# A change to a kernel

A Trainium2 kernel in Tile. Each change is traced through the code before it is run; then its result is given, and at the end why.

## The inputs

From the reference program:

~~~python
kernel_name = 'mk_macaron_d2_jaxref_r8_8c9dd1'
~~~

The reference program's inputs, by name, type and shape:

~~~text
L0_attn_x: float32 [4, 512, 128]
L0_attn_W_qkv: float32 [128, 3072]
L0_attn_RF: float32 [16, 64, 64]
L0_attn_W_out: float32 [1024, 128]
L0_attn_b_out: float32 [128]
L0_ffn_w_gate: float32 [16, 128]
L0_ffn_w1_e: float32 [16, 64, 128]
L0_ffn_w3_e: float32 [16, 64, 128]
L0_ffn_w2_e: float32 [16, 128, 64]
L0_ffn_w1_s: float32 [128, 128]
L0_ffn_w3_s: float32 [128, 128]
L0_ffn_w2_s: float32 [128, 128]
L1_attn_w_qkv: float32 [128, 3072]
L1_attn_w_o: float32 [1024, 128]
L1_attn_log_p: float32 [16, 1, 1]
L1_attn_log_a: float32 [16, 1, 1]
L1_attn_w1: float32 [32, 32]
L1_attn_b1: float32 [32]
L1_attn_w2: float32 [32, 16]
L1_attn_b2: float32 [16]
L1_ffn_Wg: float32 [128, 512]
L1_ffn_bg: float32 [512]
L1_ffn_Wu: float32 [128, 512]
L1_ffn_bu: float32 [512]
L1_ffn_Wd: float32 [512, 128]
L1_ffn_bd: float32 [128]
L1_ffn_Wq: float32 [128, 512]
L1_ffn_keys: float32 [4, 64, 2, 64]
L1_ffn_down_embed: float32 [512, 128]
L1_ffn_up_embed: float32 [512, 128]
~~~

## The kernel

This version passes the check below. Parts that the changes do not touch are left out, as marked.

~~~python
from contextlib import ExitStack
import numpy as np
import concourse.bass as bass
import concourse.tile as tile
from concourse import mybir
from concourse._compat import with_exitstack
from concourse.masks import make_identity
FP = mybir.dt.float32
AF = mybir.ActivationFunctionType
ALU = mybir.AluOpType
AX = mybir.AxisListType
PSUM = bass.MemoryType.PSUM
DRAM = bass.MemoryType.DRAM
P = 128
NB, SEQ, DIM = 4, 512, 128
NT = NB * SEQ // P
BT = SEQ // P
H, DH = 16, 64
NHP = H // 2
EPS_LN = 1e-5
NE, FE = 16, 64
NG = 4
NCH = NE * FE // P
PH, NK, TK, NX = 4, 64, 8, 512
NXC = NX // P
NEAR, NFAR = TK * NK, TK * TK
ALL = NEAR + NFAR
GQ = 8
XTOP = SEQ - GQ
RW = 640
KW = XTOP + P
GW = XTOP + 20
TW = XTOP + 72
ORDERED = {getattr(mybir.EngineType, e) for e in ("PE", "DVE", "Activation", "Pool")}
MASKED = -1.0e30
LOWEST = -3.0e38
TAKEN = -2.9e38
def bc(ap, axis, n):
    shape = list(ap.shape)
    shape.insert(axis, n)
    return ap.unsqueeze(axis).to_broadcast(shape)
def rows(q):
    a = q % 4 * 2 * H + q // 4
    return slice(a, a + 2 * H - 1, 2)
class Route:
    def __init__(u, net, i, sb, ps, tag, spare=False):
        u.net, u.nc, u.i, u.sb, u.ps, u.tag, u.spare = net, net.nc, i, sb, ps, tag, spare
    def best(u):
        nc, sb = u.nc, u.sb
        u.top8 = sb.tile([P, 2, PH, TK], FP, tag="best", name="best")
        for h in range(PH):
            nc.vector.max(u.top8[:, 1, h, :], u.sim[:, 1, h, :])
            nc.vector.max(u.top8[:, 0, h, :], u.sim[:, 0, h, TK:])
    def near(u):
        nc, sb = u.nc, u.sb
        u.al = sb.tile([P, PH, NEAR + 2 * NFAR], FP, tag="al", name="al")
        for h in range(PH):
            nc.gpsimd.tensor_tensor(
                u.al[:, h, :NEAR].rearrange("p (i j) -> p i j", j=NK),
                bc(u.sim[:, 0, h, :TK], 2, NK),
                bc(u.sim[:, 1, h], 1, TK),
                ALU.add,
            )
    def far(u):
        nc = u.nc
        for k, x in enumerate((u.top8[:, 0], u.sim[:, 0, :, :TK])):
            at = NEAR + k * NFAR
            nc.gpsimd.tensor_tensor(
                u.al[:, :, at : at + NFAR].rearrange("p h (i j) -> p h i j", j=TK),
                bc(x, 3, TK),
                bc(u.top8[:, 1], 2, TK),
                ALU.add,
            )
    def tops(u, *heads):
        if not heads[0]:
            u.top = u.sb.tile([P, PH, TK], FP, tag="top", name="top")
        for h in heads:
            u.nc.vector.max(u.top[:, h, :], u.al[:, h, NEAR:])
        if heads[-1] == PH - 1:
            u.least = u.sb.tile([P, PH], FP, tag="least", name="least")
            u.nc.vector.tensor_scalar(u.least, u.top[:, :, 0], -1.0, None, ALU.mult)
    def replace(u, *heads):
        if not heads[0]:
            u.rep = u.sb.tile([P, PH, ALL], FP, tag="rep", name="rep", bufs=1 if u.spare else 2)
        for h in heads:
            u.nc.vector.match_replace(
                u.rep[:, h, :], u.top[:, h, :], u.al[:, h, :ALL], LOWEST
            )
    def take(u, half):
        for h in (2 * half, 2 * half + 1):
            u.tops(h)
            u.replace(h)
    def norm8(u):
        nc, sb = u.nc, u.sb
        ex = sb.tile([P, PH, TK], FP, tag="ex", name="ex")
        u.z = sb.tile([P, PH], FP, tag="z", name="z")
# ... lines 97 to 105 left out
    def shift(u):
        nc = u.nc
        nc.vector.tensor_tensor(u.z, u.least, u.z, ALU.subtract)
    def exps(u):
        nc = u.nc
        if u.spare:
            u.wt = u.al[:, :, :ALL]
        else:
            u.wt = u.sb.tile([P, PH, ALL], FP, tag="wt", name="wt")
        for h in range(PH):
            nc.scalar.activation(
                u.wt[:, h, :], u.al[:, h, :ALL], AF.Exp, bias=u.z[:, h : h + 1]
            )
    def select(u):
        u.nc.vector.scalar_tensor_tensor(u.wt, u.rep, TAKEN, u.wt, ALU.is_lt, ALU.mult)
    def heads(u):
        nc, sb = u.nc, u.sb
        nc.gpsimd.tensor_tensor(u.wt[:, 0:2], u.wt[:, 0:2], u.wt[:, 2:4], ALU.add)
        u.ws = sb.tile([P, ALL + 1], FP, tag="ws", name="ws", bufs=1 if u.spare else 2)
        nc.gpsimd.tensor_tensor(u.ws[:, :ALL], u.wt[:, 0], u.wt[:, 1], ALU.add)
        x = u.net.xs[u.i]
        nc.gpsimd.tensor_tensor(x, x, u.net.bd, ALU.add)
    def last(u):
        nc = u.nc
        ws = u.ws
        nc.vector.tensor_reduce(
            ws[:, ALL : ALL + 1], ws[:, NEAR - 1 : ALL], AX.X, ALU.add
        )
        nc.vector.tensor_copy(ws[:, NEAR - 1 : NEAR], ws[:, ALL : ALL + 1])
    def turn(u):
        nc, ps = u.nc, u.ps
        u.pw = ps.tile([P, NXC, P], FP, tag=u.tag, name="pw")
        for c in range(NXC):
            nc.tensor.transpose(u.pw[:, c, :], u.ws[:, c * P : (c + 1) * P], u.net.ident)
        u.po = ps.tile([P, DIM], FP, tag=u.tag, name="po")
# ... lines 141 to 148 left out
    def weigh(u):
        nc, sb = u.nc, u.sb
        u.cT = sb.tile([P, NXC, P], FP, tag="cT", name="cT", bufs=1 if u.spare else 2)
        nc.vector.tensor_tensor(u.cT, u.pw, u.sP, ALU.mult)
    def finish(u):
        nc = u.nc
        for c in range(NXC):
            nc.tensor.matmul(
                u.po, u.cT[:, c, :], u.net.up[:, c, :], start=False, stop=(c == NXC - 1)
            )
    def add(u):
        u.net.residual(u.i, u.po, 0.5)
class Net:
    def __init__(self, ctx, tc, t):
        self.tc, self.nc, self.t = tc, tc.nc, t
        nc = self.nc
        const = ctx.enter_context(tc.tile_pool(name="const", bufs=1, reuse_waits="tile"))
        self.const = const
        self.xs, self.pinned = [], False
        self.tokens()
        self.ident = const.tile([P, P], FP, tag="ident", name="ident")
        make_identity(nc, self.ident)
        self.nhalf = const.tile([P, BT], FP, tag="nhalf", name="nhalf")
        nc.vector.memset(self.nhalf, -0.5)
    def tokens(self):
        x_tok = self.t["x"].flatten_outer_dims()
        for i in range(NT):
            xi = self.const.tile([P, DIM], FP, tag=f"x{i}", name=f"x{i}")
            eng = self.nc.sync if i % 2 else self.nc.scalar
            eng.dma_start(xi, x_tok[i * P : (i + 1) * P, :])
            self.xs.append(xi)
    def load(self, pool, name, shape, src, eng=None):
        w = pool.tile(shape, FP, tag=name, name=name)
        ins = (eng or self.nc.sync).dma_start(w, src)
        if self.pinned:
            self.tc.keep_in_program_order(ins)
        return w
    def evac(self, k, out, in_):
        if k % 2:
            self.nc.vector.tensor_copy(out, in_)
        else:
            self.nc.scalar.copy(out, in_)
    def norm_T(self, blk, sb, ps, ps_tag, keep=None):
        return self.norm_T_apply(blk, sb, ps, ps_tag, self.norm_T_stats(blk, sb), keep)
    def norm_T_stats(self, blk, sb):
        nc = self.nc
        st = sb.tile([P, BT, 6], FP, tag="ln_st", name="ln_st")
        mv = sb.tile([P, BT, 2], FP, tag="ln_mv", name="ln_mv")
        for i in range(BT):
            nc.vector.bn_stats(st[:, i, :], self.xs[blk * BT + i])
            nc.vector.bn_aggr(mv[:, i, :], st[:, i, :])
        ve = sb.tile([P, BT], FP, tag="ln_ve", name="ln_ve")
        nc.gpsimd.tensor_scalar(ve, mv[:, :, 1], EPS_LN, None, ALU.add)
        rs = sb.tile([P, BT], FP, tag="ln_rs", name="ln_rs")
        nc.gpsimd.tensor_tensor(rs, ve, self.nhalf, ALU.pow)
        return mv, rs
    def norm_T_apply(self, blk, sb, ps, ps_tag, stats, keep=None, bufs=2):
        nc = self.nc
        mv, rs = stats
        pt = ps.tile([P, SEQ], FP, tag=ps_tag, name="ln_pt")
        for i in range(BT):
            if keep is None:
                xn = sb.tile([P, DIM], FP, tag="ln_xn", name="ln_xn")
# ... lines 212 to 217 left out
        xT = sb.tile([P, SEQ], FP, tag="ln_xT", name="ln_xT", bufs=bufs)
        nc.scalar.copy(xT, pt)
        return xT
    def norm_stats(self, i, sb):
        nc = self.nc
        st = sb.tile([P, 6], FP, tag="lt_st", name="lt_st")
        mv = sb.tile([P, 2], FP, tag="lt_mv", name="lt_mv")
        nc.vector.bn_stats(st, self.xs[i])
        nc.vector.bn_aggr(mv, st)
        rs = sb.tile([P, 1], FP, tag="lt_rs", name="lt_rs")
        nc.gpsimd.tensor_scalar(rs, mv[:, 1:2], EPS_LN, None, ALU.add)
        nc.gpsimd.tensor_tensor(rs, rs, self.nhalf[:, 0:1], ALU.pow)
        return mv, rs
    def norm_apply(self, i, sb, stats):
        mv, rs = stats
        xn = sb.tile([P, DIM], FP, tag="lt_xn", name="lt_xn")
        self.nc.vector.tensor_scalar(xn, self.xs[i], mv[:, 0:1], rs, ALU.subtract, ALU.mult)
        return xn
    def norm_turn(self, xn, sb, ps, tag="mm", bufs=2):
        pt = ps.tile([P, P], FP, tag=tag, name="lt_pt")
        self.nc.tensor.transpose(pt, xn, self.ident)
        xT = sb.tile([P, P], FP, tag="lt_xT", name="lt_xT", bufs=bufs)
        self.nc.scalar.copy(xT, pt)
        return xT
    def spread(self, sb, sd, parts):
        nc = self.nc
        d = sd.tile([NE, SEQ], FP, tag="rows", name="rows")
        for a, rows in parts:
            nc.sync.dma_start(d[rows, :], a)
        w = sb.tile([P, NE // 2, SEQ], FP, tag="spread", name="spread")
        for o in range(2):
            at = d[o::2, :]
            at = bass.AP(at.tensor, at.offset, [[0, DH], *at.ap])
            nc.sync.dma_start(w[o * DH : (o + 1) * DH], at)
        return w
    def residual(self, i, psum, scale):
        self.nc.vector.scalar_tensor_tensor(self.xs[i], psum, scale, self.xs[i], ALU.mult, ALU.add)
    def moe_weights(self, pool):
        t = self.t
        self.wg0 = self.load(pool, "wg0", [P, NE], t["w_gateT"])
        self.w1 = self.load(pool, "w1", [P, NE * FE + P], t["w1T"])
        self.w3 = self.load(pool, "w3", [P, NE * FE + P], t["w3T"], self.nc.scalar)
        self.w2 = self.load(
            pool, "w2", [P, NCH + 1, DIM], t["w2T"].rearrange("(c p) h -> p c h", p=P)
        )
        self.tri = self.load(pool, "tri", [P, NE, NE], t["tri"].partition_broadcast(P))
    def moe(self, between=None):
        nc, tc = self.nc, self.tc
        with (
            tc.tile_pool(name="m_sb", bufs=2, reuse_waits="tile") as sb,
            tc.tile_pool(name="m_d", bufs=2, space=DRAM) as sd,
            tc.tile_pool(name="m_ps", bufs=5, space=PSUM, reuse_waits="tile") as ps,
            tc.tile_pool(name="m_ps1", bufs=1, space=PSUM, reuse_waits="tile") as ps1,
            tc.tile_pool(name="m_po", bufs=2, space=PSUM, reuse_waits="tile") as pso,
        ):
            def gate(blk):
                xT = self.norm_T(blk, sb, ps, "mm")
                pl = ps1.tile([P, BT, NE], FP, tag="gate", name="pl")
# ... lines 276 to 279 left out
                s = sb.tile([P, BT, NE], FP, tag="s", name="s")
                nc.scalar.activation(s, pl, AF.Sigmoid)
                s4 = s.rearrange("p t (g k) -> p (t g) k", k=NE // NG)
                hi = sb.tile([P, BT * NG, 2], FP, tag="hi", name="hi")
                lo = sb.tile([P, BT * NG, 2], FP, tag="lo", name="lo")
                nc.vector.tensor_tensor(hi, s4[:, :, 0:4:2], s4[:, :, 1:4:2], ALU.max)
                nc.vector.tensor_tensor(lo, s4[:, :, 0:4:2], s4[:, :, 1:4:2], ALU.min)
                m1 = sb.tile([P, BT * NG], FP, tag="m1", name="m1")
                m2 = sb.tile([P, BT * NG], FP, tag="m2", name="m2")
                m3 = sb.tile([P, BT * NG], FP, tag="m3", name="m3")
# ... lines 290 to 293 left out
                gs = sb.tile([P, BT, NG], FP, tag="gs", name="gs")
                nc.vector.tensor_tensor(gs.rearrange("p t g -> p (t g)"), m1, m2, ALU.add)
                def rank(v, n, tag):
                    gt = sb.tile([P, BT, n, n], FP, tag=f"gt{tag}", name="gt", bufs=1)
                    eq = sb.tile([P, BT, n, n], FP, tag=f"eq{tag}", name="eq", bufs=1)
                    other, own = bc(v, 2, n), bc(v, 3, n)
                    tri = bc(self.tri[:, :n, :n], 1, BT)
                    nc.vector.tensor_tensor(eq, other, own, ALU.is_equal)
                    nc.gpsimd.tensor_tensor(eq, eq, tri, ALU.mult)
                    nc.vector.tensor_tensor(gt, other, own, ALU.is_gt)
                    nc.gpsimd.tensor_tensor(gt, gt, eq, ALU.add)
                    r = sb.tile([P, BT, n], FP, tag=f"rk{tag}", name="rk")
                    nc.vector.tensor_reduce(r, gt, AX.X, ALU.add)
                    return r
                ok = rank(gs, NG, "g")
                nc.vector.tensor_scalar(ok, ok, 1.5, None, ALU.is_lt)
                mk = sb.tile([P, BT, NE], FP, tag="mk", name="mk")
# ... lines 311 to 316 left out
                w = sb.tile([P, BT, NE], FP, tag="wsel", name="w")
# ... lines 318 to 325 left out
                ws = sb.tile([P, BT], FP, tag="ws", name="ws")
# ... lines 327 to 330 left out
                pc = ps1.tile([NE, SEQ], FP, tag="gate", name="pcT")
                for i in range(BT):
                    nc.tensor.transpose(pc[:, i * P : (i + 1) * P], w[:, i, :], self.ident)
                cT = sb.tile([NE, SEQ], FP, tag="cT", name="cT")
                nc.vector.tensor_copy(cT, pc)
                return xT, self.spread(sb, sd, [(cT, slice(0, NE))])
            def experts(blk, xT, cw):
                hT = sb.tile([P, NCH + 1, SEQ], FP, tag="hT", name="hT")
                for c in range(NCH + 1):
                    pg = ps.tile([P, SEQ], FP, tag="mm", name="pg")
                    nc.tensor.matmul(pg, self.w1[:, c * P : (c + 1) * P], xT, start=True, stop=True)
                    pu = ps.tile([P, SEQ], FP, tag="mm", name="pu")
                    nc.tensor.matmul(pu, self.w3[:, c * P : (c + 1) * P], xT, start=True, stop=True)
                    g = sb.tile([P, SEQ], FP, tag="g", name="g", bufs=4)
# ... lines 345 to 350 left out
                for i in range(BT):
                    po = pso.tile([P, DIM], FP, tag="po", name="po")
# ... lines 353 to 367 left out
    def linear_loads(self, pool):
        t = self.t
        self.wqkT = self.load(
            pool, "wqkT", [P, 2 * NHP, DIM], t["W_qkT"].rearrange("(c p) i -> p c i", p=P)
        )
        self.rf = self.load(pool, "rf", [P, NHP, DH], t["RFp"])
        self.wvT = self.load(pool, "wvT", [P, NHP, DIM], t["W_vT"].rearrange("(c p) i -> p c i", p=P))
        self.wout = self.load(
            pool, "wout", [P, NHP, DIM], t["W_out"].rearrange("(c p) o -> p c o", p=P)
        )
    def linear_fold(self, pool):
        nc, tc = self.nc, self.tc
        self.wf = wf = pool.tile([P, 2, H * DH], FP, tag="wf", name="wf")
        self.wvo = wvo = pool.tile([P, NHP, 2, DIM], FP, tag="wvo", name="wvo")
        self.bout = self.load(pool, "bout", [P, DIM], self.t["b_out"].partition_broadcast(P))
        self.tiny = pool.tile([P, 1], FP, tag="tiny", name="tiny")
        nc.vector.memset(self.tiny, 1e-6)
        with tc.tile_pool(name="af_ps", bufs=4, space=PSUM, reuse_waits="tile") as ps:
            for s in range(2):
                for odd in range(2):
                    r = slice(odd * DH, (odd + 1) * DH)
                    pf = ps.tile([P, NHP, DH], FP, tag="pf", name="pf")
# ... lines 390 to 399 left out
                    pw = ps.tile([P, NHP // 2, DIM], FP, tag="pf", name="pw")
# ... lines 401 to 406 left out
    def linear_attn(self):
        nc, tc, wf = self.nc, self.tc, self.wf
        with (
            tc.tile_pool(name="a_w", bufs=1, reuse_waits="tile") as wp,
            tc.tile_pool(name="a_sb", bufs=2, reuse_waits="tile") as sb,
            tc.tile_pool(name="a_d", bufs=2, space=DRAM) as sd,
            tc.tile_pool(name="a_ps", bufs=5, space=PSUM, reuse_waits="tile") as ps,
            tc.tile_pool(name="a_po", bufs=3, space=PSUM, reuse_waits="tile") as pso,
        ):
            kbs = []
            for j in range(2):
                kb = wp.tile([P, NHP, 32], FP, tag=f"kb{j}", name=f"kb{j}")
                nc.gpsimd.memset(kb, 0.0)
                kbs.append(kb)
            def features(b):
                xn = sb.tile([P, BT, DIM + 1], FP, tag="xn", name="xn")
# ... lines 423 to 427 left out
                phk = sb.tile([P, BT, H * DH], FP, tag="phk", name="phk", bufs=1)
                for i in range(BT):
                    for half in range(2):
                        cols = slice(half * SEQ, (half + 1) * SEQ)
                        pk = ps.tile([P, SEQ], FP, tag="mm", name="pk")
# ... lines 433 to 439 left out
                phq = sb.tile([P, NHP, SEQ], FP, tag="phq", name="phq")
                for c in range(NHP):
                    pq = ps.tile([P, SEQ], FP, tag="mm", name="pq")
# ... lines 443 to 447 left out
                U = sb.tile([P, NHP, DIM + 1], FP, tag="U", name="U")
                c0 = 0
                for k, n in enumerate((3, 3, 2)):
                    pu = pso.tile([P, n, DIM + 1], FP, tag="po", name="pu")
# ... lines 452 to 469 left out
                pd = pso.tile([P, SEQ], FP, tag="po", name="pd")
# ... lines 471 to 481 left out
                rd = sb.tile([P, SEQ], FP, tag="rd", name="rd")
# ... lines 483 to 490 left out
            def output(b, phq, U, rn):
                UT = sb.tile([P, NHP, P], FP, tag="UT", name="UT", bufs=1)
                M = sb.tile([P, NHP, DIM], FP, tag="M", name="M")
                for half in range(2):
                    cs = range(half * 4, half * 4 + 4)
                    pt = ps.tile([P, 4, P], FP, tag="mm", name="pt")
# ... lines 497 to 499 left out
                    pm = ps.tile([P, 4, DIM], FP, tag="mm", name="pm")
# ... lines 501 to 515 left out
                for i in range(BT):
                    py = pso.tile([P, DIM], FP, tag="po", name="py")
# ... lines 518 to 530 left out
    def peer_weights(self, pool, soon):
        t, nc = self.t, self.nc
        D = NX
# ... lines 534 to 542 left out
        self.wsim = pool.tile([P, 2 * PH * NK], FP, tag="wsim", name="wsim")
        self.wqT = self.load(soon, "wqT", [P, PH, DIM], t["WqT"].rearrange("(c p) i -> p c i", p=P))
        self.kT = self.load(soon, "keysT", [P, PH, NK], t["keysT"])
    def peer_fold(self):
        nc, tc = self.nc, self.tc
        with tc.tile_pool(name="pf_ps", bufs=1, space=PSUM, reuse_waits="tile") as ps:
            for odd in range(2):
                r = slice(odd * NK, (odd + 1) * NK)
                pm = ps.tile([P, PH, NK], FP, tag=f"pm{odd}", name="pm")
                for k in range(PH):
                    nc.tensor.matmul(
                        pm[:, k, :], self.wqT[r, k, :], self.kT[r, k, :], start=True, stop=True
                    )
                dst = self.wsim.rearrange("p (k o n) -> p k o n", o=2, n=NK)
                nc.vector.tensor_copy(dst[:, :, odd, :], pm)
    def peer(self, then):
        nc, tc = self.nc, self.tc
        with (
            tc.tile_pool(name="p_sb", bufs=2, reuse_waits="tile") as sb,
            tc.tile_pool(name="p_ps", bufs=4, space=PSUM, reuse_waits="tile") as ps,
            tc.manual_schedule(engines=ORDERED),
        ):
            blocks = {}
            class Block:
                def __init__(u, blk):
                    u.blk, u.sims = blk, []
                    u.stats = self.norm_T_stats(blk, sb)
                def norm(u):
                    u.xT = self.norm_T_apply(u.blk, sb, ps, "mm", u.stats, bufs=1)
                    u.hT = sb.tile([P, NXC, SEQ], FP, tag="hT", name="hT")
                    u.sP = sb.tile([P, NXC, SEQ], FP, tag="sP", name="sP")
                def quarter(u, c):
                    pq = ps.tile([P, 2 * PH * NK], FP, tag="mm", name="psim")
# ... lines 576 to 578 left out
                    sim = sb.tile([P, 2, PH, NK], FP, tag="sim", name="sim", bufs=4)
# ... lines 580 to 582 left out
                    pg = ps.tile([P, SEQ], FP, tag="mm", name="pg")
                    nc.tensor.matmul(pg, self.wg[:, cols], u.xT, start=True, stop=True)
                    pd = ps.tile([P, SEQ], FP, tag="mm", name="pd")
                    nc.tensor.matmul(pd, self.downT[:, cols], u.xT, start=True, stop=True)
                    pu = ps.tile([P, SEQ], FP, tag="mm", name="pu")
                    nc.tensor.matmul(pu, self.wu[:, cols], u.xT, start=True, stop=True)
                    g = sb.tile([P, SEQ], FP, tag="g", name="g")
# ... lines 590 to 601 left out
            for i in range(-3, NT + 3):
# ... lines 603 to 625 left out
                a.best()
                e.add()
                f.stats(i - 1)
                a.near()
# ... lines 630 to 643 left out
                f.values_in(i - 2)
                if part == 1 and 0 < blk + 1 < NB:
                    blocks[blk + 1] = Block(blk + 1)
                if part == BT - 1 and 0 < blk + 1 < NB:
                    blocks[blk + 1].norm()
                d.last()
    def attn_weights(self, pool, first):
        t, nc = self.t, self.nc
        self.aw = self.load(first, "aw", [P, 3 * H * DH], t["a_w_qkv"])
        self.awo = self.load(pool, "awo", [P, NHP, DIM], t["a_w_o"].rearrange("(c p) o -> p c o", p=P))
        self.cos = self.load(first, "cos", [P, SEQ], t["cosT"])
        self.sin = self.load(first, "sin", [P, SEQ], t["sinT"])
        H2 = 2 * H
        self.w1s = pool.tile([P, H2], FP, tag="w1s", name="w1s")
        self.b1 = pool.tile([P, 1], FP, tag="b1", name="b1")
# ... lines 659 to 662 left out
        self.w2b = pool.tile([P, H, 2], FP, tag="w2b", name="w2b")
# ... lines 664 to 666 left out
    def distances(self, pool, sb, sd, keep):
        nc, t = self.nc, self.t
        self.kz = pool.tile([P, KW], FP, tag="kz", name="kz")
        R = RW // P * H
        lp = sb.tile([R, 2], FP, tag="lp", name="lp")
        b2 = sb.tile([R, 1], FP, tag="b2", name="b2")
# ... lines 673 to 675 left out
        def log1p(out, y, n, tag):
            u = sb.tile([R, n], FP, tag=f"u{tag}", name="u")
            d = sb.tile([R, n], FP, tag=f"d{tag}", name="d")
            nc.vector.tensor_scalar(u, y, 1.0, None, ALU.add)
            nc.vector.tensor_scalar(d, u, -1.0, 1e-30, ALU.add, ALU.max)
            nc.vector.reciprocal(d, d)
            nc.vector.tensor_tensor(d, d, y, ALU.mult)
            nc.scalar.activation(u, u, AF.Ln)
            nc.vector.tensor_tensor(out, u, d, ALU.mult)
        ab = sb.tile([R, 2], FP, tag="ab", name="ab")
        nc.vector.tensor_scalar(ab, lp, -1.0, None, ALU.mult)
        nc.vector.tensor_tensor(ab, ab, lp, ALU.min)
        nc.scalar.activation(ab, ab, AF.Exp)
        sp = sb.tile([R, 2], FP, tag="sp", name="sp")
        log1p(sp, ab, 2, "s")
        pos = sb.tile([R, 2], FP, tag="pos", name="pos")
        nc.vector.tensor_scalar_max(pos, lp, 0.0)
        nc.vector.tensor_tensor(sp, sp, pos, ALU.add)
        nc.vector.tensor_scalar(y, y, sp[:, 1:2], None, ALU.mult)
        r = sb.tile([R, P], FP, tag="r", name="r")
        log1p(r, y, P, "r")
        nc.vector.tensor_scalar(r, r, sp[:, 0:1], -1.0, ALU.mult, ALU.mult)
        r2 = sb.tile([R, P], FP, tag="r2", name="r2")
        nc.vector.tensor_scalar(r2, r, b2, None, ALU.add)
        nc.gpsimd.memset(r2[SEQ // P * H :, :], MASKED)
        rows1 = sd.tile([H, RW], FP, tag="rows1", name="rows1")
        rows2 = sd.tile([H, RW], FP, tag="rows2", name="rows2")
# ... lines 703 to 707 left out
        self.near = keep.tile([4, H, TW], FP, tag="near", name="near")
        for q in range(4):
            nc.sync.dma_start(self.near[q], rows1[:, 3 - q : 3 - q + TW])
    def peer_and_scores(self, sd):
        nc, tc = self.nc, self.tc
        with (
            tc.tile_pool(name="q_1", bufs=1, reuse_waits="tile") as s1,
            tc.tile_pool(name="q_sb", bufs=2, reuse_waits="tile") as sb,
            tc.tile_pool(name="q_s", bufs=4, reuse_waits="tile") as ss,
            tc.tile_pool(name="q_ps2", bufs=2, space=PSUM, reuse_waits="tile") as ps2,
        ):
            kT = {}
            class Tile:
                def __init__(u, n):
                    u.n, (u.b, u.ib) = n, divmod(n, BT)
                    u.J = (u.ib + 1) * P
                    u.stats = self.norm_stats(n, sb)
                def norm(u):
                    u.xn = self.norm_apply(u.n, sb, u.stats)
                def turned(u, ps):
                    u.xT = self.norm_turn(u.xn, sb, ps)
                def rotate(u, s, ps):
                    if not s:
                        dst = u.q = s1.tile([P, 4, 2, P], FP, tag="q", name="q")
                    else:
                        if not u.ib:
                            kT[u.b] = s1.tile([P, 4, 2, SEQ], FP, tag="k", name="k")
# ... lines 735 to 738 left out
                    for i in range(2):
                        p = ps.tile([P, 2, 2, P], FP, tag="mm", name="p")
# ... lines 741 to 749 left out
                        t1 = ss.tile([P, 2, 2, P], FP, tag="t1", name="t1", bufs=2)
                        t2 = ss.tile([P, 2, 2, P], FP, tag="t2", name="t2", bufs=2)
                        flat = [x.rearrange("p t a i -> p (t a) i") for x in (t1, t2, p)]
                        nc.vector.tensor_tensor(flat[0], flat[2], cos, ALU.mult)
                        nc.vector.tensor_tensor(flat[1], flat[2], sin, ALU.mult)
                        u.ts.append((t1, t2))
                def rotated(u, s):
                    for i, (t1, t2) in enumerate(u.ts):
                        to = u.dst[:, 2 * i : 2 * i + 2]
                        nc.gpsimd.tensor_tensor(to[:, :, 0], t1[:, :, 0], t2[:, :, 1], ALU.subtract)
                        nc.gpsimd.tensor_tensor(to[:, :, 1], t1[:, :, 1], t2[:, :, 0], ALU.add)
                def values_in(u, ps):
                    v = ss.tile([P, H * DH], FP, tag="st", name="v")
                    for half in range(2):
                        pv = ps.tile([P, SEQ], FP, tag="mm", name="pv")
                        w = slice((4 + half) * SEQ, (5 + half) * SEQ)
                        nc.tensor.matmul(pv, u.xT, self.aw[:, w], start=True, stop=True)
                        nc.scalar.copy(v[:, half * SEQ : (half + 1) * SEQ], pv)
                    u.v = sd.tile([P, H * DH], FP, tag="V", name="V")
                    nc.sync.dma_start(u.v, v)
                def scores(u, t):
                    J = u.J
                    if not t:
                        u.S = sd.tile([P, H, SEQ], FP, tag="S", name="S")
                    u.pq = pq = [ps2.tile([P, 2, SEQ], FP, tag="two", name="pq") for _ in range(2)]
# ... lines 775 to 785 left out
                def copies(u, t):
                    J = u.J
                    for o in range(2):
                        st = ss.tile([P, 2, SEQ], FP, tag="st", name="st")
                        x = u.pq[o][:, :, :J]
                        nc.scalar.mul(st[:, :, :J], x, DH**-0.5)
                        h = 4 * t + 2 * o
                        nc.sync.dma_start(u.S[:, h : h + 2, :J], st[:, :, :J])
            self.tiles = []
            class Then:
                def __init__(u, ps):
                    u.ps = ps
                def stats(u, n):
                    if 0 <= n < NT:
                        self.tiles.append(Tile(n))
                def norm(u, n):
                    if 0 <= n < NT:
                        self.tiles[n].norm()
                def turned(u, n):
                    if 0 <= n < NT:
                        self.tiles[n].turned(u.ps)
                def rotate(u, n, s):
                    if 0 <= n < NT:
                        self.tiles[n].rotate(s, u.ps)
                def rotated(u, n, s):
                    if 0 <= n < NT:
                        self.tiles[n].rotated(s)
                def scores(u, n, t):
                    if 0 <= n < NT:
                        self.tiles[n].scores(t)
                def copies(u, n, t):
                    if 0 <= n < NT:
                        self.tiles[n].copies(t)
                def values_in(u, n):
                    if 0 <= n < NT:
                        self.tiles[n].values_in(u.ps)
            self.peer(Then)
    def attn(self, out):
        nc, tc = self.nc, self.tc
        with (
            tc.tile_pool(name="t_1", bufs=1, reuse_waits="tile") as s1,
            tc.tile_pool(name="t_sb", bufs=2, reuse_waits="tile") as sb,
            tc.tile_pool(name="t_f", bufs=10, reuse_waits="tile") as sf,
            tc.tile_pool(name="t_e", bufs=2, reuse_waits="tile") as se,
            tc.tile_pool(name="t_d", bufs=4, space=DRAM) as sd,
            tc.tile_pool(name="t_ph", bufs=1, space=PSUM, reuse_waits="tile") as psh,
            tc.tile_pool(name="t_ps", bufs=4, space=PSUM, reuse_waits="tile") as ps,
            tc.manual_schedule(engines=ORDERED),
        ):
            vs = {}
            class Pair:
                def __init__(u, unit, g0):
                    u.unit, u.t, u.g0, u.n = unit, unit.t, g0, (4, 2, 1, 1)[unit.t.ib]
                    g1 = g0 + 2 * u.n - 1
                    u.gs = [g1 - k for k in range(2 * u.n)]
                    u.q0 = unit.q0 + g1 * GQ
                    u.J = u.t.ib * P + u.q0 + GQ
                    u.off = XTOP - u.t.ib * P - u.q0
                def load_hidden(u):
                    J, m = u.J, 4 * u.n
                    w = rows4.pop(0)
                    rows4.append(w)
                    if u.n == 1:
                        if w not in fixed:
                            fixed.append(w)
                            x = self.near
                            nc.sync.dma_start(
                                w[1::2],
                                bass.AP(x.tensor, x.offset, [[TW, 4 * H], [0, m], [1, GW]]),
                            )
                        x, to = u.t.S[u.q0 + 4 : u.q0 + 8], w[0::2, 0, u.off : u.off + J]
                        nc.sync.dma_start(
                            bass.AP(to.tensor, to.offset, [to.ap[0], [GW + 4, m], [1, J]]),
                            bass.AP(
                                x.tensor, x.offset, [[SEQ, 4 * H], [-4 * H * SEQ, m], [1, J]]
                            ),
                        )
                        ats = [u.off + 4 * s for s in range(m)]
                        u.G = [w[:, s : s + 1, a : a + J] for s, a in enumerate(ats)]
                        return
                    if w in fixed:
                        fixed.remove(w)
                    G = w.rearrange("p m j -> p (m j)")[:, : 4 * SEQ]
                    G = G.rearrange("p (m j) -> p m j", m=m)
                    for x, at, step in (
                        (u.t.S[u.q0 + 4 : u.q0 + 8], 0, -4 * H * SEQ),
                        (self.near[:, :, u.off :], u.off, 4),
                    ):
                        kind = int(step > 0)
                        pitch = (SEQ, TW)[kind]
                        nc.sync.dma_start(
                            G[kind::2, :, :J],
                            bass.AP(x.tensor, x.offset, [[pitch, 4 * H], [step, m], [1, J]]),
                        )
                    u.G = [G.rearrange("p (n s) w -> p s n w", s=4)[:, s, :, :J] for s in range(4)]
                def load(u):
                    J, m = u.J, 2 * u.n
                    u.F = sf.tile([P, m, SEQ // u.n], FP, tag="F", name="F")
                    for half in range(2):
                        x = u.t.S[u.q0 + 4 * half : u.q0 + 4 * half + 4]
                        nc.sync.dma_start(
                            u.F[half::2, :, :J],
                            bass.AP(
                                x.tensor, x.offset, [[SEQ, 4 * H], [-GQ * H * SEQ, m], [1, J]]
                            ),
                        )
                def masks(u):
                    J = u.J
                    base = self.kz[:, u.off : u.off + J]
                    win = bass.AP(base.tensor, base.offset, [base.ap[0], [GQ, 2 * u.n], [1, J]])
                    nc.gpsimd.tensor_tensor(u.F[:, :, :J], u.F[:, :, :J], win, ALU.add)
                    if J < u.t.J:
                        nc.gpsimd.memset(u.F[:, :, J : u.t.J], 0.0)
                def mix1(u, busy):
                    J, n, u.busy = u.J, u.n, busy
                    ph = psh.tile([P, 4, n, SEQ // n], FP, tag="four", name="ph")
                    for x in range(4):
                        for r in range(4):
                            at = slice(32 * r, 32 * (r + 1))
                            nc.tensor.matmul(
                                ph[32 * x : 32 * (x + 1), r, :, :J],
                                self.w1s[at],
                                u.G[x ^ 1][at],
                                start=True,
                                stop=True,
                                tile_position=(32 * r, 32 * x),
                            )
                    u.ht = sb.tile([P, 4, n, SEQ // n], FP, tag="ht", name="ht")
                    u.x, ht = ph[:, :, :, :J], u.ht[:, :, :, :J]
                    if busy:
                        nc.vector.tensor_copy(ht, u.x)
                        u.x = ht
                def gelu(u):
                    nc.scalar.activation(u.ht[:, :, :, : u.J], u.x, AF.Gelu, bias=self.b1)
                def mix2(u):
                    J = u.J
                    pf = [ps.tile([P, u.n, SEQ // u.n], FP, tag="one", name="pf") for _ in range(2)]
# ... lines 923 to 934 left out
                    for k, g in enumerate(u.gs):
                        F = u.F[:, k, :J]
                        nc.vector.tensor_tensor_reduce(
# ... lines 938 to 941 left out
                            -LOWEST,
                            ALU.add,
                            ALU.min,
                            mn[:, g : g + 1],
                        )
                def exps(u):
                    mn, sm = u.unit.mn, u.unit.sm
                    for k, g in enumerate(u.gs):
                        F = u.F[:, k, : u.J]
                        nc.scalar.activation(
                            F,
                            F,
                            AF.Exp,
                            bias=mn[:, g : g + 1],
                            scale=-1.0,
                            accum_out=sm[:, g : g + 1],
                        )
                def turn(u):
                    nj, m = u.t.ib + 1, 2 * u.n
                    if not u.g0:
                        wT = s1.tile([P, BT * H * DH], FP, tag="wT", name="wT")
# ... lines 963 to 966 left out
                    for j0 in range(0, nj, j1):
                        js = range(j0, min(j0 + j1, nj))
                        for s0 in range(0, m, w):
                            pt = ps.tile([P, SEQ], FP, tag="one", name="pt")
# ... lines 971 to 987 left out
            class Unit:
                def __init__(u, t, q0):
                    u.t, u.q0, u.nq = t, q0, P if t.ib < 2 else P // 2
                    u.ng = u.nq // GQ
                    u.mn = sb.tile([P, u.ng], FP, tag="mn", name="mn", bufs=3)
                    u.parts = [Pair(u, g) for g in range(0, u.ng, (8, 4, 2, 2)[t.ib])]
                def softmax(u):
                    u.sm = sb.tile([P, u.ng], FP, tag="sm", name="sm", bufs=2)
                    for p in u.parts:
                        p.exps()
                def invert(u):
                    nc.vector.reciprocal(u.sm, u.sm)
                def norms(u):
                    pn = ps.tile([u.ng, P], FP, tag="one", name="pn")
                    nc.tensor.transpose(pn, u.sm, self.ident)
                    sT = sb.tile([u.ng, H, 2, 4], FP, tag="sT", name="sT")
                    nc.vector.tensor_copy(sT, pn.rearrange("g (r h q) -> g h q r", h=H, q=2))
                    d = sd.tile([H, u.nq], FP, tag="sd", name="sd")
# ... lines 1006 to 1008 left out
                    u.rn = sb.tile([P, NHP, u.nq], FP, tag="rn", name="rn")
# ... lines 1010 to 1013 left out
                def values(u):
                    nj, nq = u.t.ib + 1, P // 2
                    if not u.q0:
                        u.t.aT = s1.tile([P, NHP, P], FP, tag="aT", name="aT")
                    for x in range(0, u.nq, nq):
                        po = ps.tile([P, NHP, nq], FP, tag="one", name="po")
# ... lines 1020 to 1036 left out
            def project(t):
                py = ps.tile([P, DIM], FP, tag="one", name="py")
                for c in range(NHP):
                    nc.tensor.matmul(
                        py,
                        t.aT[:, c, :],
                        self.awo[:, c, :],
                        start=(c == 0),
                        stop=(c == NHP - 1),
                    )
                self.residual(t.n, py, 1.0)
            rows4 = [s1.tile([P, 4, GW], FP, tag=f"rows4_{k}", name="rows4") for k in range(3)]
            fixed = []
            class Experts(Route):
                def __init__(u, i):
                    Route.__init__(u, self, i, se, ps, "one", True)
                    u.stats = self.norm_stats(i, se)
                def norm(u):
                    u.xn = self.norm_apply(u.i, se, u.stats)
                def turned(u):
                    u.xT = self.norm_turn(u.xn, se, ps, "one", 4)
                def keys(u):
                    pq = ps.tile([P, 2 * PH * NK], FP, tag="one", name="psim")
                    nc.tensor.matmul(pq, u.xT, self.wsim, start=True, stop=True)
                    u.sim = se.tile([P, 2, PH, NK], FP, tag="sim", name="sim", bufs=1)
                    nc.scalar.copy(u.sim.rearrange("p a h k -> p (a h k)"), pq)
                def dense(u):
                    u.pd = pd = psh.tile([P, 4, NXC, P], FP, tag="four", name="pd")
# ... lines 1065 to 1073 left out
                    u.sP = se.tile([P, NXC, P], FP, tag="sP", name="sP", bufs=1)
                    u.hT = se.tile([P, NXC, P], FP, tag="hT", name="hT", bufs=1)
# ... lines 1076 to 1080 left out
                def gate(u):
                    for c in range(NXC):
                        nc.vector.scalar_tensor_tensor(
                            u.hT[:, c, :],
                            u.pd[:, 2, c, :],
                            self.bu[:, c : c + 1],
                            u.hT[:, c, :],
                            ALU.add,
                            ALU.mult,
                        )
                def store(u):
                    nc.sync.dma_start(out[u.i * P : (u.i + 1) * P, :], self.xs[u.i])
                    stored.append(u.i)
            units = [Unit(t, q) for t in self.tiles for q in range(0, P, P if t.ib < 2 else P // 2)]
            pairs = [p for u in units for p in u.parts]
            todo, middle, weights, late, stored = {}, {}, {}, {}, []
            def at(k, f, *a):
                todo.setdefault(k, []).append((f, a))
            waiting, mixed, turns = list(pairs), {}, []
            ready, routed, last_u = [], None, None
            dense, turned, busy, k = -1, 0, False, 0
            def load(n):
                if n < len(pairs):
                    pairs[n].load_hidden()
                    pairs[n].load()
            def values_of(t):
                v = s1.tile([P, H * DH], FP, tag="v", name="v", bufs=6)
                nc.sync.dma_start(v, t.v)
                vs[t.n] = v
            def finished(t):
                u = Experts(t.n)
                at(k + 1, u.norm)
                end(k + 1, u.turned)
                end(k + 4, ready.append, u)
            def end(k, f, *a):
                late.setdefault(k, []).append((f, a))
            def run(todo):
                for f, a in todo.pop(k, ()):
                    f(*a)
            load(0)
            load(1)
            waiting[0].masks()
            while len(stored) < NT:
                if waiting and dense != k:
                    load(len(pairs) - len(waiting) + 2)
                second = mixed.pop(k - 2, None)
                if second and second is second.unit.parts[0] and not second.unit.q0:
                    values_of(second.t)
                if second and not second.busy:
                    second.mix2()
                run(todo)
                if turns and turns[0][1] <= k:
                    p = turns.pop(0)[0]
                    p.turn()
                    if p is p.unit.parts[-1]:
                        n = max(k + 1, p.unit.end + 5)
                        at(n, p.unit.values)
                        if p.unit.q0 + p.unit.nq == P:
                            at(n + 1, project, p.t)
                            end(n + 1, finished, p.t)
                run(middle)
                if second and second.busy:
                    second.mix2()
                first = None
                if dense == k:
                    last_u.dense()
                    middle.setdefault(k + 1, []).insert(0, (last_u.gate, ()))
                elif waiting:
                    first = waiting.pop(0)
                    first.mix1(busy)
                    mixed[k], busy = first, False
                run(weights)
                if first:
                    first.gelu()
                    if waiting:
                        waiting[0].masks()
                run(late)
                full = second.unit if second and second is second.unit.parts[-1] else None
                experts = fresh = None
                if routed and k >= routed.soonest and (full or not waiting and not mixed):
                    experts, routed = routed, None
                busy = busy or full is not None or experts is not None
                if not routed and ready:
                    routed = fresh = ready.pop(0)
                    fresh.soonest = k + 4
                    fresh.keys()
                if experts:
                    nc.scalar.preload_act_table_set("natural_log_exp_and_others")
                    experts.norm8()
                if full:
                    full.softmax()
                    full.end = k + int(experts is not None)
                    late.setdefault(full.end + 2, []).insert(0, (full.invert, ()))
                    at(full.end + 3, full.norms)
                    if dense == k + 1 and waiting:
                        dense = k + 2
                    turns.extend((p, k + 2) for p in full.parts)
                if experts:
                    u = last_u = experts
                    dense, turned = (k + 3 if waiting else max(k + 1, turned)), k + 7
                    weights[k + 1] = [(u.replace, (2, 3)), (u.shift, ()), (u.exps, ())]
                    end(k + 4, u.select)
                    end(k + 4, u.heads)
                    end(k + 6, u.last)
                    middle.setdefault(k + 7, []).extend(
                        (g, ()) for g in (u.turn, u.weigh, u.finish)
                    )
                    end(k + 7, u.add)
                    at(k + 11, u.store)
                if fresh:
                    u = fresh
                    end(k + 1, u.near)
                    at(k + 2, u.best)
                    end(k + 2, u.far)
                    end(k + 3, u.tops, 0, 1, 2, 3)
                    end(k + 4, u.replace, 0, 1)
                k += 1
@with_exitstack
def net(ctx: ExitStack, tc: tile.TileContext, t: dict, out: bass.AP):
    nc = tc.nc
    n = Net(ctx, tc, t)
    aw = ctx.enter_context(tc.tile_pool(name="aw", bufs=1, reuse_waits="tile"))
    pw = ctx.enter_context(tc.tile_pool(name="pw", bufs=1, reuse_waits="tile"))
    nd = ctx.enter_context(tc.tile_pool(name="nd", bufs=1, space=DRAM))
    projections = ExitStack()
    qw = projections.enter_context(
        tc.tile_pool(name="qw", bufs=1, side="right", reuse_waits="tile")
    )
    with tc.tile_pool(name="mw", bufs=1, reuse_waits="tile") as mw:
        n.moe_weights(mw)
        with (
            tc.tile_pool(name="lw", bufs=1, reuse_waits="tile") as lw,
            tc.tile_pool(name="k_sb", bufs=1, reuse_waits="tile") as ks,
            tc.tile_pool(name="k_d", bufs=1, space=DRAM) as kd,
        ):
            def between(ps):
                n.pinned = True
                n.distances(aw, ks, kd, nd)
                n.linear_loads(lw)
                n.peer_weights(pw, mw)
                n.attn_weights(aw, qw)
                n.pinned = False
            n.moe(between)
            n.linear_fold(mw)
# ... lines 1225 to 1227 left out
    with tc.tile_pool(name="sd", bufs=NT, space=DRAM) as sd:
# ... lines 1229 to 1231 left out
def rope_tables():
    f = np.float32
    inv = f(1.0) / np.power(f(10000.0), np.arange(0, DH, 2, dtype=f) / f(DH))
    ang = np.outer(np.arange(SEQ, dtype=f), inv).astype(f).T
    return np.concatenate([np.cos(ang)] * 4), np.concatenate([np.sin(ang)] * 4)
def laid_out(i):
    def cat(*a):
        return np.concatenate(a, axis=1)
# ... lines 1240 to 1271 left out
def kernel(**inputs):
    import concourse.bacc as bacc
    from concourse.bass_utils import run_bass_kernel_spmd as run
    nc = bacc.Bacc("TRN2", target_bir_lowering=False, num_devices=1)
    arrays, t = {}, {}
    for name, a in laid_out({k: np.asarray(v) for k, v in inputs.items()}).items():
        arrays[f"in_{name}_dram"] = a
        dt = mybir.dt.from_np(a.dtype)
        t[name] = nc.dram_tensor(f"in_{name}_dram", a.shape, dt, kind="ExternalInput").ap()
    out = nc.dram_tensor("out_0_dram", (NB, SEQ, DIM), FP, kind="ExternalOutput").ap()
# ... lines 1282 to 1286 left out
~~~

## The check

Each version is built for the chip and then run in the instruction-level simulator with its race detector on. The run must end, and the outputs must be finite and agree with the reference within bounds. A version can fail by a data race, a semaphore race, a deadlock, NaN or inf, wrong values, a read of memory that it has not written, or a refusal by the build. The simulator fills memory that was never written with NaN and refuses most reads of bytes that still belong to an earlier tile. Tile gives a tile its slot at its first write; tiles of one tag take their slots in the order in which the code first writes them, while other ready work may be reordered; a deadlock over slots is found when the kernel is built.

## Change 1, to the kernel above

~~~diff
--- before.py
+++ after.py
@@ -1098,7 +1098,7 @@
                 todo.setdefault(k, []).append((f, a))
             waiting, mixed, turns = list(pairs), {}, []
             ready, routed, last_u = [], None, None
-            dense, turned, busy, k = -1, 0, False, 0
+            dense, turned, burst, due, busy, k = -1, 0, -9, 0, False, 0
             def load(n):
                 if n < len(pairs):
                     pairs[n].load_hidden()
@@ -1110,8 +1110,8 @@
             def finished(t):
                 u = Experts(t.n)
                 at(k + 1, u.norm)
-                end(k + 1, u.turned)
-                end(k + 4, ready.append, u)
+                end(k + 2 if waiting else k + 1, u.turned)
+                end(k + 3 if waiting else k + 1, ready.append, u)
             def end(k, f, *a):
                 late.setdefault(k, []).append((f, a))
             def run(todo):
@@ -1123,7 +1123,7 @@
             while len(stored) < NT:
                 if waiting and dense != k:
                     load(len(pairs) - len(waiting) + 2)
-                second = mixed.pop(k - 2, None)
+                second = mixed.pop(k, None)
                 if second and second is second.unit.parts[0] and not second.unit.q0:
                     values_of(second.t)
                 if second and not second.busy:
@@ -1148,7 +1148,8 @@
                 elif waiting:
                     first = waiting.pop(0)
                     first.mix1(busy)
-                    mixed[k], busy = first, False
+                    due = max(due + 1, k + (3 if k in (burst + 1, burst + 2) else 2))
+                    mixed[due], busy = first, False
                 run(weights)
                 if first:
                     first.gelu()
@@ -1162,7 +1163,7 @@
                 busy = busy or full is not None or experts is not None
                 if not routed and ready:
                     routed = fresh = ready.pop(0)
-                    fresh.soonest = k + 4
+                    fresh.soonest = k + (5 if waiting else 4)
                     fresh.keys()
                 if experts:
                     nc.scalar.preload_act_table_set("natural_log_exp_and_others")
@@ -1172,20 +1173,20 @@
                     full.end = k + int(experts is not None)
                     late.setdefault(full.end + 2, []).insert(0, (full.invert, ()))
                     at(full.end + 3, full.norms)
-                    if dense == k + 1 and waiting:
-                        dense = k + 2
                     turns.extend((p, k + 2) for p in full.parts)
                 if experts:
-                    u = last_u = experts
-                    dense, turned = (k + 3 if waiting else max(k + 1, turned)), k + 7
+                    u, burst = experts, k
+                    last_u = u
+                    dense, turned = (k + 3 if waiting else max(k + 1, turned)), k + (7 if waiting else 5)
                     weights[k + 1] = [(u.replace, (2, 3)), (u.shift, ()), (u.exps, ())]
-                    end(k + 4, u.select)
-                    end(k + 4, u.heads)
-                    end(k + 6, u.last)
-                    middle.setdefault(k + 7, []).extend(
+                    n = 0 if waiting else 1
+                    end(k + 4 - n, u.select)
+                    end(k + 4 - n, u.heads)
+                    end(k + 6 - 2 * n, u.last)
+                    middle.setdefault(k + 7 - 2 * n, []).extend(
                         (g, ()) for g in (u.turn, u.weigh, u.finish)
                     )
-                    end(k + 7, u.add)
+                    end(k + 7 - 2 * n, u.add)
                     at(k + 11, u.store)
                 if fresh:
                     u = fresh
~~~

### Trace

1. The diff, hunk by hunk.
 - Scheduler state gains `burst = -9` and `due = 0`.
 - `finished`: `turned` goes to the late list of k+2 while `waiting`, else k+1; `ready.append` goes to k+3, else k+1. It touches `lt_xn`, `lt_xT` (4 slots) and one "one" bank.
 - `second = mixed.pop(k, None)`: the key is now the due step.
 - `due = max(due + 1, k + (3 if k in (burst + 1, burst + 2) else 2))`: touches the lifetimes of `ht` (2 slots), `F` (10) and `mn`.
 - `fresh.soonest`: k+5 while `waiting`, else k+4.
 - The move of `dense` to k+2 on a full unit is removed.
 - On a burst: `burst` and `last_u` are set. Without `waiting`, `turned` is k+5, select and heads k+3, last k+4, turn/weigh/finish/add k+5. It touches `rep`, `ws`, `cT`, `sP`, `hT` (one slot each) and `al` (two).

2. Can a pair in `mixed` be skipped or overwritten? `due` rises by at least 1 per pair and is at least k+2, and `k += 1` visits every value. Trips: p0 at k=0 has due 2, p1 due 3, p2 due 4. So every key is unique and is popped exactly once.

3. Does the extra step need a third `ht`? Take a burst at b. The pair started at b has due b+2 (`burst` is set later in that trip), b+1 gives b+4, b+2 gives b+5, b+3 is the dense trip and starts none, b+4 gives b+6. At b+2 the pair due then runs `second.mix2()` before `first.mix1(busy)`, so one slot is free. At b+4 the pair from b+1 runs `mix2` before the new `mix1`. Never more than two `ht` are live, because `if dense == k:` takes the start at b+3. The two `mix2` places, busy and not busy, both precede `mix1`.

4. Does anything move dense away from b+3 now? With the block removed, `dense` changes only on a burst. Bursts lie at least 4 apart, by `fresh.soonest`, so b+3 is not overwritten. A full unit at b+2 followed by dense at b+3 adds no clash: `pd` takes the single "four" slot after the gelu of b+2 has released it, and `gate` runs in `middle` of b+4 before that trip's `mix1`.

5. Long trace of the steps, to test the slots. Units per batch have 2, 4, 4, 4, 4, 4 pairs.
 - p0, p1: full at 3, turns at 5 and 6, values 8, finished 9, `turned` 11, ready 12. Tile 0 is fresh at 12, soonest 17.
 - Second unit: full 7, turns 9-12, finished 14, `turned` 16, ready 17.
 - Units 3 and 4: full 11 and 15. Unit 5: full 19, the burst of tile 0; tile 1 is fresh at 19, soonest 24, dense 22.
 - Unit 6: starts 18, 19, 20, 21; due 20, 21, 23, 24; full 24, the burst of tile 1, exactly at soonest. Dense 27.
 - Batch 1: full 26, then 31 (burst of tile 2, ready at 25), 36, 40 (tile 3), 45 (tile 4), 50 (tile 5). Batch 2 repeats this 26 later: 52, 57, 62, 66.

6. Can `lt_xT` with 4 slots block the PE or ScalarE order? An `xT` lives from `turned` to its dense. Tile 3: 33 to 43. Tile 4: 35 to 48. Tile 5: 40 to 53. Tile 6 from 49. At most three are live, so `turned` never waits for a later dense. With `ready` on a later step than `turned`, or after it in the same list, `keys` always finds `u.xT`.

7. Can `F`, 10 slots, deadlock? `load` of p(j) needs the turn of p(j-10). p24 loads at 23, p14 turned at 21. p28 loads at 28, p18 turned at 26. p32 loads at 32, p22 turned at 30. p38 loads at 39, p28 turned at 38. p40 loads at 41, p30 turned at 40. p42 loads at 44, p32 turned at 42. p46 loads at 49, p36 turned at 47. In each tested case the releasing turn comes in an earlier trip, so the ordered engines cannot close a cycle. The delayed `mix2` costs nothing here, as the dense trip holds back starts by the same one step.

8. Is the single `wT` overwritten before `values`? For a four-part unit full at kf, turns run kf+2..kf+5 and values at kf+6. The next turn comes from kf+6 on, and `run(todo)` precedes `p.turn()` in the trip. The two-part unit full at 26 queues behind the previous turns 26-29: it turns at 30 and 31, values at 32; the previous unit's values run at 30 in `todo`, before the turn of 30. The next turn is 33. The order holds.

9. Routing tiles while `waiting`. For tile 1, fresh at 19 in the same trip as the burst of tile 0, `replace(0, 1)` sits in the late list of 23, as does `select` of tile 0. The `if experts:` block appends before `if fresh:`, so `select` releases the single `rep` first. `ws` of tile 0 is read by `turn` at 26; the next heads is 28. `sP` and `hT` are used up to 26; the next dense is 27. Two `al` suffice: heads at 23 frees the first, tile 2's near comes at 26.

10. The tail, where the new offsets apply. By the period of 26, the last unit starts at 96, 97, 98, 99; tile 12's burst is 97 with `waiting` non-empty, dense 100, turn 104. At 102 the unit is full, `waiting` is empty and tile 13 bursts: `max(103, 104)` gives dense 104. There `run(middle)` carries tile 12's turn, weigh and finish before `last_u.dense()`; the right side of the tuple assignment uses the old `turned`, so 104 is the value meant.
 - Tile 13: exps 103, select and heads 105, gate 105, last 106, turn 107, add 107. Heads precedes last, gate precedes turn.
 - `ws`: tile 12 reads it at 104, tile 13 writes it at 105. Good by one step.
 - Tile 14: finished at 99 after the pop, so `turned` and ready at 100; fresh at 102, soonest 106; replace at 106 after select at 105. Burst 106, since `run(late)` precedes the test. Dense `max(107, 107)` follows tile 13's turn in the same trip. Gate 108, heads 109, turn 111.
 - Tile 15: values 108, finished 109, fresh 110, burst 114, dense 115, turn 119, store 125, after add at 119.

11. Do PSUM "one" tiles stall, with 4 slots? At 107 `pw` and `po` are taken, `pw` is released by `weigh`, and `po` by `add` in the late list. No `mix2` runs by then. While `waiting`, a busy `mix2` adds two banks beside `po`, and `turned` adds one. The release at `add` follows in the same trip. `dense`, `turn`, `mix2` and `values` are partly left out, but the diff does not alter their bodies.

12. The hardware side: `fresh.soonest` and the moves add no new kind of instruction; issue order changes, and with it which pairs `mix1(busy)` copies into `ht` before the gelu. Each engine in `ORDERED` keeps program order, and cross-engine waits come from the tiles' accesses. Residual updates of `xs` by heads and add still follow `finished`'s statistics.

13. Weighing. The riskiest new access is tile 14's dense writing `sP` and `hT` at 107 while tile 13's turn and weigh read them there; `max(k + 1, turned)` together with `run(middle)` before dense closes it. The two `ht` slots are the next closest, closed by the empty start at b+3. No fault was found on the printed lines, so the forecast is a pass.

Verdict before the run: it passes the check (chance of passing: 91 in 100).

### Result

The version passed the check. It also gave the right result on a Trainium2 chip.

## Why change 1 passed

A near version deadlocked:

~~~text
DeadlockException: Deadlock detected!
Tile ht_8443 (needed by I-8444, InstTensorCopy from kernel.py::916) is waiting for a slot of tag 'ht' (without tag= or offset=, a tile's tag is its name) of pool 't_sb' (bufs=2); all of that tag's slots are held by ht_8286, ht_8373.
Tile F_8590 (needed by I-8591, InstDMACopy from kernel.py::886) is waiting for a slot of tag 'F' (without tag= or offset=, a tile's tag is its name) of pool 't_f' (bufs=10); all of that tag's slots are held by F_7682, F_7738, F_7807, F_7867, F_8036, F_8108, F_8179, F_8306, F_8402, F_8522.
[cut]
~~~

From that version to this one:

~~~diff
--- before.py
+++ after.py
@@ -1174,6 +1174,4 @@
                     late.setdefault(full.end + 2, []).insert(0, (full.invert, ()))
                     at(full.end + 3, full.norms)
-                    if dense == k + 1 and waiting:
-                        dense = k + 2
                     turns.extend((p, k + 2) for p in full.parts)
                 if experts:
~~~

The easiest place to break is the two-slot `ht` tag after a burst at trip b. The line `due = max(due + 1, k + (3 if k in (burst + 1, burst + 2) else 2))` makes the pairs started at b+1 and b+2 due at b+4 and b+5. Trip b+3 therefore runs no `mix2`, while both `ht` slots are held. The two slots suffice there if b+3 also starts no pair. `dense` = b+3 gives that, through `if dense == k:` ahead of `elif waiting:`.

The near version keeps `if dense == k + 1 and waiting:` with `dense = k + 2`. The burst at 24 sets `dense` to 27, and the two-part unit is full at 26, so `dense` moves to 28. Trip 27 then calls `mix1` while the pairs of 25 and 26 wait for `mix2` at 28 and 29. `busy` is set by the full unit, so the writer is `nc.vector.tensor_copy(ht, u.x)`, which matches the InstTensorCopy in the message. The two holders are likely those two pairs; the message does not name trips. The `mix2` of trip 28 belongs to a busy pair, so it comes after `run(todo)`, where `norms` of the unit full at 24 transposes `u.sm`; `invert` writes `u.sm` on the ordered VectorE in the late list of trip 27, behind the waiting copy. The `F` shortage likely follows, since turns stop behind it.

The slot count and the program order come from the code; the deadlock and the tag that lacks a slot come from the message.

The trace in hindsight. The forecast was right. Steps 3 and 4 decided it: starts at b+1 and b+2 are due b+4 and b+5, and removing the block keeps the dense trip at b+3. Step 5 holds the exact case, burst 24, full 26, dense 27, and its numbers recount. Step 13 ranks the `sP` and `hT` reuse at 107 above `ht`, whereas the near run shows `ht` as the place that breaks. Step 7 tests chosen pairs only, and step 11 rests partly on left-out bodies; the pass settles that these slots suffice at build time, and the chip run gave the right result.

To carry over. When a software pipeline delays the consumer of a two-slot tile, check that the trip with no consumer also starts no producer, and that no other rule can move that empty trip.
